# A change to a kernel

A Trainium2 kernel in Tile for eight cores. Each change is traced through the code before it is run; then its result is given, and at the end why.

## The reference

~~~python
import numpy as np
import jax
import jax.numpy as jnp
def _softmax(x, axis=-1):
    return jax.nn.softmax(x, axis=axis)
def _gelu(x):
    return jax.nn.gelu(x, approximate=True)
def _silu(x):
    return jax.nn.silu(x)
def _sigmoid(x):
    return jax.nn.sigmoid(x)
def _layernorm(x, axis=-1, eps=1e-5):
    m = jnp.mean(x, axis=axis, keepdims=True)
    v = jnp.var(x, axis=axis, keepdims=True)
    return (x - m) / jnp.sqrt(v + eps)
def _scatter_add(tgt, idx, src, axis=0):
    return tgt.at[idx].add(src)
def _segment_sum(src, seg, n):
    return jax.ops.segment_sum(src, seg, n)
kernel_name = 'mk_adj_preln_d2_adj_512_86c548'
def setup_float32(seed: int = 0):
    np.random.seed(seed)
    _w = jnp.asarray
    def _rec_inputs():
        import jax
        import jax.numpy as jnp
        _gk = jax.random.key(0)
        x = -0.0003929 + 0.9999 * jax.random.normal(jax.random.fold_in(_gk, 1), (32, 512, 512), jnp.float32)
        _w = (1.0 + jnp.arange(512, dtype=jnp.float32)) ** -0.5
        _w = _w / _w.mean()
        _pij = jnp.clip(0.0078125 * _w[:, None] * _w[None, :], 0.0, 1.0)
        _a = jax.random.uniform(jax.random.fold_in(_gk, 2), (512, 512)) < _pij
        _a = jnp.logical_or(_a, jnp.eye(512, dtype=bool))
        _af = _a.astype(jnp.float32)
        _af = _af * jax.random.uniform(jax.random.fold_in(_gk, 3), (512, 512), jnp.float32, 0.05, 1)
        adj = _af
        return x, adj
    x, adj = _rec_inputs()
    def _L0_gnn_setup():
        import jax, jax.numpy as jnp
        import numpy as np
        B, N, D, O = (8, 4096, 512, 512)
        key = jax.random.key(0)
        k1, k2, k3, k4 = jax.random.split(key, 4)
        x = jax.random.normal(k1, (B, N, D), dtype=jnp.float32)
        adj = jax.random.uniform(k2, (N, N), dtype=jnp.float32)
        weight = jax.random.normal(k3, (D, O), dtype=jnp.float32) * 0.02
        bias = jax.random.normal(k4, (O,), dtype=jnp.float32) * 0.02
        return {'x': x, 'adj': adj, 'weight': weight, 'bias': bias}
    _L0_gnn_all = _L0_gnn_setup()
    _L0_gnn_in = {k: v for k, v in _L0_gnn_all.items() if k in ('weight', 'bias', )}
    del _L0_gnn_all
    def _L1_gnn_setup():
        import jax, jax.numpy as jnp
        import numpy as np
        B, N, D, H = (4, 2048, 512, 8)
        HD = D // H
        key = jax.random.key(0)
        ks = jax.random.split(key, 10)
        x = jax.random.normal(ks[0], (B, N, D), dtype=jnp.float32)
        adj = (jax.random.uniform(ks[1], (N, N)) < 0.1).astype(jnp.float32)
        s = 1.0 / np.sqrt(D)
        Wq = jax.random.normal(ks[2], (D, D), dtype=jnp.float32) * s
        Wk = jax.random.normal(ks[3], (D, D), dtype=jnp.float32) * s
        Wv = jax.random.normal(ks[4], (D, D), dtype=jnp.float32) * s
        Wo = jax.random.normal(ks[5], (D, D), dtype=jnp.float32) * s
        bq = jnp.zeros((D,), jnp.float32)
        bk = jnp.zeros((D,), jnp.float32)
        bv = jnp.zeros((D,), jnp.float32)
        bo = jnp.zeros((D,), jnp.float32)
        return {'x': x, 'adj': adj, 'Wq': Wq, 'bq': bq, 'Wk': Wk, 'bk': bk, 'Wv': Wv, 'bv': bv, 'Wo': Wo, 'bo': bo}
    _L1_gnn_all = _L1_gnn_setup()
    _L1_gnn_in = {k: v for k, v in _L1_gnn_all.items() if k in ('Wq', 'bq', 'Wk', 'bk', 'Wv', 'bv', 'Wo', 'bo', )}
    del _L1_gnn_all
    return {
        "x": x,
        "adj": adj,
        "L0_gnn_weight": _L0_gnn_in["weight"],
        "L0_gnn_bias": _L0_gnn_in["bias"],
        "L1_gnn_Wq": _L1_gnn_in["Wq"],
        "L1_gnn_bq": _L1_gnn_in["bq"],
        "L1_gnn_Wk": _L1_gnn_in["Wk"],
        "L1_gnn_bk": _L1_gnn_in["bk"],
        "L1_gnn_Wv": _L1_gnn_in["Wv"],
        "L1_gnn_bv": _L1_gnn_in["bv"],
        "L1_gnn_Wo": _L1_gnn_in["Wo"],
        "L1_gnn_bo": _L1_gnn_in["bo"],
    }
def reference_float32(x, adj, L0_gnn_weight, L0_gnn_bias, L1_gnn_Wq, L1_gnn_bq, L1_gnn_Wk, L1_gnn_bk, L1_gnn_Wv, L1_gnn_bv, L1_gnn_Wo, L1_gnn_bo):
    import jax
    import jax.numpy as jnp
    def _L0_gnn_ref(x, adj, weight, bias):
        import jax, jax.numpy as jnp
        import numpy as np
        B, N, D, O = (8, 4096, 512, 512)
        y = jnp.einsum('nm,bmd->bnd', adj, x)
        out = jnp.einsum('bnd,do->bno', y, weight) + bias
        return out
    def _L1_gnn_ref(x, adj, Wq, bq, Wk, bk, Wv, bv, Wo, bo):
        import jax, jax.numpy as jnp
        import numpy as np
        B, N, D, H = (4, 2048, 512, 8)
        HD = D // H
        b, n, d = x.shape
        q = (x @ Wq + bq).reshape(b, n, H, HD)
        k = (x @ Wk + bk).reshape(b, n, H, HD)
        v = (x @ Wv + bv).reshape(b, n, H, HD)
        scores = jnp.einsum('bqhd,bkhd->bhqk', q, k) / jnp.sqrt(jnp.float32(HD))
        scores = scores + (1.0 - adj)[None, None, :, :] * -1000000000.0
        attn = jax.nn.softmax(scores, axis=-1)
        out = jnp.einsum('bhqk,bkhd->bqhd', attn, v).reshape(b, n, d)
        return out @ Wo + bo
    h = jnp.maximum(_layernorm(x, axis=-1), 0.0)
    x = x + _L0_gnn_ref(h, adj, L0_gnn_weight, L0_gnn_bias)
    h = jnp.maximum(_layernorm(x, axis=-1), 0.0)
    x = x + _L1_gnn_ref(h, adj, L1_gnn_Wq, L1_gnn_bq, L1_gnn_Wk, L1_gnn_bk, L1_gnn_Wv, L1_gnn_bv, L1_gnn_Wo, L1_gnn_bo)
    return x
def setup_inputs():
    return {k: jnp.asarray(v).astype(jnp.bfloat16) for k, v in setup_float32(0).items()}
def reference(**inputs):
    out = reference_float32(**{k: v.astype(jnp.float32) for k, v in inputs.items()})
    return jax.tree.map(lambda v: v.astype(jnp.bfloat16), out)
~~~

## The kernel

This version passes the check below.

~~~python
from concourse import mybir
from concourse.masks import make_identity
from concourse.kernels.custom_comms.mesh import tile_mesh_allgather_device
FP32 = mybir.dt.float32
BF16 = mybir.dt.bfloat16
ACT = mybir.ActivationFunctionType
ALU = mybir.AluOpType
AX = mybir.AxisListType
P = 128
T = 4
N = 512
H = 8
HD = 64
NB = 4
EPS = 1e-5
def input_shard_spec():
    return {"x": (("core_a", "core_b", "hbm"), None, None)}
def kernel(tc, ins, outs):
    from contextlib import ExitStack
    nc = tc.nc
    x, adj, out = ins["x"], ins["adj"], outs[0]
    with ExitStack() as stack:
        pool = lambda name, bufs, **k: stack.enter_context(tc.tile_pool(name=name, bufs=bufs, **k))
        const = pool("const", 1)
        work = pool("work", 2)
        small = pool("small", 3)
        ppool = pool("pp", 10)
        opool = pool("oo", 2)
        xpool = pool("xx", 3)
        psS = stack.enter_context(tc.psum_pool(name="psS", bufs=2))
        psM = stack.enter_context(tc.psum_pool(name="psM", bufs=2))
        psO = stack.enter_context(tc.psum_pool(name="psO", bufs=2))
        xs = []
        def load_x(b):
            xt = work.tile([P, T, N], BF16, name="xt")
            src = x[b, :, :].rearrange("(t p) d -> p t d", p=P)
            if b == 0:
                for t in range(T):
                    nc.sync.dma_start(out=xt[:, t, :], in_=src[:, t, :])
            else:
                nc.sync.dma_start(out=xt[:], in_=src)
            return xt
        xs.append(load_x(0))
        adj_n = const.tile([P, T, N], BF16, name="adj_n")
        nc.scalar.dma_start(out=adj_n[:], in_=adj[:, :].rearrange("(t p) m -> p t m", p=P))
        W = {}
        def load_w(k, eng):
            w = const.tile([P, T, N], BF16, name="w_" + k)
            eng.dma_start(out=w[:], in_=ins[k][:, :].rearrange("(t p) o -> p t o", p=P))
            W[k] = w
        b0 = const.tile([P, N], BF16, name="b0")
        nc.scalar.dma_start(out=b0[:], in_=ins["L0_gnn_bias"][:].partition_broadcast(P))
        load_w("L0_gnn_weight", nc.scalar)
        load_w("L1_gnn_Wq", nc.sync)
        load_w("L1_gnn_Wk", nc.sync)
        load_w("L1_gnn_Wv", nc.sync)
        load_w("L1_gnn_Wo", nc.sync)
        bo = const.tile([P, N], BF16, name="bo")
        nc.sync.dma_start(out=bo[:], in_=ins["L1_gnn_bo"][:].partition_broadcast(P))
        ident = const.tile([P, P], BF16, name="ident")
        make_identity(nc, ident[:])
        halves = const.tile([P, T], FP32, name="halves")
        nc.gpsimd.memset(halves[:], -0.5)
        pid = nc.sync.partition_id()
        bcol = const.tile([P, 3, T], BF16, name="bcol")
        for i, k in enumerate(("L1_gnn_bq", "L1_gnn_bk", "L1_gnn_bv")):
            nc.gpsimd.dma_start(out=bcol[:, i, :], in_=ins[k][:].rearrange("(t p) -> p t", p=P))
        bcf = const.tile([P, 3, T], FP32, name="bcf")
        adjT = const.tile([P, T, N], BF16, name="adjT")
        def transpose4(dst, src, evac):
            ps = psM.tile([P, T, P], BF16, name="mm")
            for c in range(T):
                nc.tensor.transpose(ps[:, c, :], src[:, c * P : (c + 1) * P], ident[:])
            evac(dst, ps[:])
        for t in range(T):
            transpose4(adjT[:, :, t * P : (t + 1) * P], adj_n[:, t, :], nc.scalar.copy)
        ET = const.tile([P, T, N], BF16, name="ET")
        def make_mask():
            nc.vector.tensor_copy(bcf[:], bcol[:])
            e_n = const.tile([P, T, N], BF16, name="e_n")
            for t in range(T):
                amax = small.tile([P, 1], FP32, name="amax")
                nc.vector.tensor_reduce(out=amax[:], in_=adj_n[:, t, :], axis=AX.X, op=ALU.max)
                nmx = small.tile([P, 1], FP32, name="nmx")
                nc.vector.tensor_scalar(nmx[:], amax[:], -1.0, -1e9, ALU.add, ALU.mult)
                m = work.tile([P, N], FP32, name="m")
                nc.vector.tensor_scalar(m[:], adj_n[:, t, :], -1.0, 1e9, ALU.add, ALU.mult)
                nc.scalar.activation(e_n[:, t, :], m[:], ACT.Exp, bias=nmx[:])
                yield
                transpose4(ET[:, :, t * P : (t + 1) * P], e_n[:, t, :], nc.vector.tensor_copy)
                yield
        bo2 = const.tile([P, N], FP32, name="bo2")
        def make_bo2():
            bvb = const.tile([P, T, P], BF16, name="bvb")
            nc.vector.tensor_copy(bvb[:], bcol[:, 2, :].unsqueeze(2).to_broadcast([P, T, P]))
            ps = psM.tile([P, N], FP32, name="mm")
            for c in range(T):
                nc.tensor.matmul(ps[:], bvb[:, c, :], W["L1_gnn_Wo"][:, c, :], start=c == 0, stop=c == T - 1)
            nc.vector.tensor_tensor(bo2[:], ps[:], bo[:], ALU.add)
        vaug = []
        for i in range(2):
            v = const.tile([P, T, H, HD + 1], BF16, name=f"vaug{i}")
            nc.gpsimd.memset(v[:, :, :, HD : HD + 1], 1.0)
            vaug.append(v)
        def ln_tile(src):
            st = small.tile([P, 6], FP32, name="st", bufs=6)
            mv = small.tile([P, 2], FP32, name="mv", bufs=6)
            nc.vector.bn_stats(st[:], src)
            nc.vector.bn_aggr(mv[:], st[:])
            ve = small.tile([P, 1], FP32, name="ve", bufs=6)
            nc.vector.tensor_scalar(ve[:], mv[:, 1:2], EPS, None, ALU.add)
            rs = small.tile([P, 1], FP32, name="rs", bufs=6)
            nc.gpsimd.tensor_tensor(rs[:], ve[:], halves[:, 0:1], ALU.pow)
            return mv, rs
        def gemm(lhs, rhs, evac, nchunk=T):
            for i in range(nchunk):
                ps = psM.tile([P, N], FP32, name="mm")
                for c in range(T):
                    nc.tensor.matmul(ps[:], lhs(c, i), rhs(c), start=c == 0, stop=c == T - 1)
                evac(i, ps)
                yield
        state = {}
        def ln1(b):
            xt = xs[b]
            h = work.tile([P, T, N], BF16, name="h")
            for t in range(T):
                mv, rs = ln_tile(xt[:, t, :])
                nm = small.tile([P, 1], FP32, name="nm", bufs=6)
                nc.vector.scalar_tensor_tensor(nm[:], mv[:, 0:1], -1.0, rs[:], ALU.mult, ALU.mult)
                nc.scalar.activation(h[:, t, :], xt[:, t, :], ACT.Relu, scale=rs[:], bias=nm[:])
            xb = xpool.tile([P, T, N], FP32, name="x2")
            for t in range(T):
                nc.gpsimd.tensor_tensor(xb[:, t, :], xt[:, t, :], b0[:], ALU.add)
            if b + 1 < NB:
                xs.append(load_x(b + 1))
            return h, xb
        def stageA(b):
            h, xb = state.pop(("ln1", b))
            yT = work.tile([P, T, N], BF16, name="yT")
            yield from gemm(
                lambda c, i: h[:, c, i * P : (i + 1) * P],
                lambda c: adjT[:, c, :],
                lambda i, ps: nc.scalar.copy(yT[:, i, :], ps[:]),
            )
            hn = work.tile([P, T, N], BF16, name="hn")
            def x2_evac(i, ps):
                nc.vector.tensor_tensor(xb[:, i, :], ps[:], xb[:, i, :], ALU.add)
                mv, rs = ln_tile(xb[:, i, :])
                nc.vector.tensor_scalar(hn[:, i, :], xb[:, i, :], mv[:, 0:1], rs[:], ALU.subtract, ALU.mult)
            yield from gemm(
                lambda c, i: yT[:, c, i * P : (i + 1) * P],
                lambda c: W["L0_gnn_weight"][:, c, :],
                x2_evac,
            )
            if b + 1 < NB:
                state["ln1", b + 1] = ln1(b + 1)
            hT = work.tile([P, T, N], BF16, name="hT")
            for t in range(T):
                transpose4(hT[:, :, t * P : (t + 1) * P], hn[:, t, :], lambda d, s: nc.vector.tensor_scalar(d, s, 0.0, None, ALU.max))
                yield
            qk = []
            for j, k in enumerate(("L1_gnn_Wq", "L1_gnn_Wk")):
                z = work.tile([P, T, N], BF16, name="qT" if j == 0 else "kT")
                yield from gemm(
                    lambda c, i: W[k][:, c, i * P : (i + 1) * P],
                    lambda c: hT[:, c, :],
                    lambda i, ps: nc.scalar.activation(z[:, i, :], ps[:], ACT.Identity, bias=bcf[:, j, i : i + 1]),
                )
                qk.append(z)
            v = vaug[b % 2]
            state[b] = (qk[0], qk[1], v, xb)
            yield from gemm(
                lambda c, i: hT[:, c, i * P : (i + 1) * P],
                lambda c: W["L1_gnn_Wv"][:, c, :],
                lambda i, ps: nc.vector.tensor_copy(v[:, i, :, 0:HD], ps[:].rearrange("p (h d) -> p h d", h=H)),
            )
        def scores(b, hp, kt2, pts):
            qT, kT, v, xb = state[b]
            tiles = []
            for kt in (2 * kt2, 2 * kt2 + 1):
                ps = psS.tile([P, 2, N], FP32, name="S")
                for i in range(2):
                    sl = slice(i * HD, (i + 1) * HD)
                    nc.tensor.matmul(ps[:, i, :], kT[sl, hp, kt * P : (kt + 1) * P], qT[sl, hp, :], start=True, stop=True, tile_position=(i * HD, 0))
                tiles.append((kt, ps))
            for kt, ps in tiles:
                pe = work.tile([P, 2, N], BF16, name="pe", bufs=3)
                nc.scalar.activation(pe[:], ps[:], ACT.Exp, scale=0.125)
                pt = ppool.tile([P, 2, N], BF16, name="pt")
                nc.vector.tensor_tensor(pt[:], pe[:], ET[:, kt, :].unsqueeze(1).to_broadcast([P, 2, N]), ALU.mult)
                pts.append(pt)
        def av(b, on, pts, hd):
            v = state[b][2]
            po = psO.tile([P, T, HD + 1], FP32, name="O")
            for qt in range(T):
                for kt in range(T):
                    nc.tensor.matmul(po[:, qt, :], pts[kt][:, hd % 2, qt * P : (qt + 1) * P], v[:, kt, hd, :], start=kt == 0, stop=kt == T - 1)
            ri = small.tile([P, T, 1], FP32, name="ri")
            nc.vector.reciprocal(ri[:], po[:, :, HD : HD + 1])
            nc.vector.tensor_tensor(on[:, :, hd, :], po[:, :, 0:HD], ri[:].to_broadcast([P, T, HD]), ALU.mult)
        def send(b, y, t0, t1):
            n = (t1 - t0) * P * N
            mine = nc.dram_tensor(f"mine{b}_{t0}", [n], BF16)
            every = nc.dram_tensor(f"every{b}_{t0}", [8 * n], BF16)
            nc.sync.dma_start(out=mine[:].rearrange("(t p d) -> p t d", t=t1 - t0, p=P), in_=y[:, t0:t1, :])
            tile_mesh_allgather_device(tc, every[:], mine[:], replica_groups=[list(range(8))])
            nc.sync.dma_start(
                out=out[:, :, :].rearrange("(r b) n d -> b r (n d)", b=NB)[b][:, t0 * P * N : t1 * P * N],
                in_=every[:].rearrange("(r e) -> r e", r=8),
                cond=pid == 0,
            )
        def finish(b, on):
            xb = state[b][3]
            for t in range(T):
                nc.gpsimd.tensor_tensor(xb[:, t, :], xb[:, t, :], bo2[:], ALU.add)
            oT = work.tile([P, T, N], BF16, name="oT")
            for t in range(T):
                transpose4(oT[:, :, t * P : (t + 1) * P], on[:, t, :, :].rearrange("p h d -> p (h d)"), nc.scalar.copy)
                yield
            y = work.tile([P, T, N], BF16, name="y")
            yield from gemm(
                lambda c, i: oT[:, c, i * P : (i + 1) * P],
                lambda c: W["L1_gnn_Wo"][:, c, :],
                lambda i, ps: nc.vector.tensor_tensor(y[:, i, :], ps[:], xb[:, i, :], ALU.add),
            )
            send(b, y, 0, T)
            yield
        def take(g, n):
            for _ in range(n):
                if next(g, 1) is not None:
                    return
        def drain(g):
            for _ in g:
                pass
        nothing = iter(())
        with tc.manual_schedule(engines={mybir.EngineType.PE}):
            mask = make_mask()
            state["ln1", 0] = ln1(0)
            A = stageA(0)
            for _ in range(8):
                take(A, 1)
                take(mask, 1)
            drain(mask)
            make_bo2()
            drain(A)
            prev = None
            F = nothing
            for b in range(NB):
                A = stageA(b + 1) if b + 1 < NB else nothing
                on = opool.tile([P, T, H, HD], BF16, name="on")
                pts = {}
                plan = [(3, 0), (3, 0), (2, 5), (0, 4), (5, 0), (4, 0), (3, 0), (4, 0)]
                for s in range(8):
                    hp, kt2 = s // 2, s % 2
                    scores(b, hp, kt2, pts.setdefault(hp, []))
                    na, nf = plan[s]
                    if s < 2:
                        if prev is not None:
                            av(prev[0], prev[1], prev[2], 6 + s)
                            if s == 1:
                                F = finish(prev[0], prev[1])
                    else:
                        av(b, on, pts[s // 2 - 1], s - 2)
                    take(A, na)
                    take(F, nf)
                drain(A)
                drain(F)
                prev = (b, on, pts[3])
            av(prev[0], prev[1], prev[2], 6)
            av(prev[0], prev[1], prev[2], 7)
            drain(finish(prev[0], prev[1]))
~~~

## The check

Each version is built for the chip and then run in the instruction-level simulator with its race detector on. The run must end, and the outputs must be finite and agree with the reference within bounds. A version can fail by a data race, a semaphore race, a deadlock, NaN or inf, wrong values, a read of memory that it has not written, or a refusal by the build. The simulator fills memory that was never written with NaN and refuses most reads of bytes that still belong to an earlier tile. Tile gives a tile its slot at its first write; tiles of one tag take their slots in the order in which the code first writes them, while other ready work may be reordered; a deadlock over slots is found when the kernel is built. The race detector takes semaphore waits and drains, with what follows from them, as order. Queue order serves between TensorE's matmuls and transposes, except in the row-tile case below; on another engine it does not order a compute instruction's write after an earlier compute instruction's read, whatever the distance. It also counts as data races, when nothing orders them, two engines on one PSUM bank and 32-partition quadrant, reads included; two matmuls from different row tiles of one tiling mode into one bank and quadrant; and two Pool instructions in which different Q7 cores both read or both write the same 16 partitions, the cores being counted from each operand's start partition. A wait on an engine's compute instruction covers its earlier compute instructions. Most reads of SBUF or PSUM bytes last written under another tensor's name are refused, padding included.

## Change 1, to the kernel above

~~~diff
--- before.py
+++ after.py
@@ -42,7 +42,9 @@
             return xt
         xs.append(load_x(0))
         adj_n = const.tile([P, T, N], BF16, name="adj_n")
-        nc.scalar.dma_start(out=adj_n[:], in_=adj[:, :].rearrange("(t p) m -> p t m", p=P))
+        adj_v = adj[:, :].rearrange("(t p) m -> p t m", p=P)
+        nc.scalar.dma_start(out=adj_n[:, 0:2, :], in_=adj_v[:, 0:2, :])
+        nc.scalar.dma_start(out=adj_n[:, 2:4, :], in_=adj_v[:, 2:4, :])
         W = {}
         def load_w(k, eng):
             w = const.tile([P, T, N], BF16, name="w_" + k)
@@ -66,116 +68,140 @@
         for i, k in enumerate(("L1_gnn_bq", "L1_gnn_bk", "L1_gnn_bv")):
             nc.gpsimd.dma_start(out=bcol[:, i, :], in_=ins[k][:].rearrange("(t p) -> p t", p=P))
         bcf = const.tile([P, 3, T], FP32, name="bcf")
+        now = [0.0]
+        pend = []
+        seq = [0]
+        def at(dt, fn):
+            seq[0] += 1
+            pend.append((now[0] + dt, seq[0], fn))
+        def adv(dt):
+            end = now[0] + dt
+            while True:
+                due = [e for e in pend if e[0] <= end]
+                if not due:
+                    break
+                e = min(due, key=lambda e: e[:2])
+                pend.remove(e)
+                now[0] = max(now[0], e[0])
+                e[2]()
+            now[0] = end
+        def flush():
+            while pend:
+                adv(1.0)
         adjT = const.tile([P, T, N], BF16, name="adjT")
-        def transpose4(dst, src, evac):
-            ps = psM.tile([P, T, P], BF16, name="mm")
-            for c in range(T):
-                nc.tensor.transpose(ps[:, c, :], src[:, c * P : (c + 1) * P], ident[:])
-            evac(dst, ps[:])
-        for t in range(T):
-            transpose4(adjT[:, :, t * P : (t + 1) * P], adj_n[:, t, :], nc.scalar.copy)
         ET = const.tile([P, T, N], BF16, name="ET")
-        def make_mask():
-            nc.vector.tensor_copy(bcf[:], bcol[:])
-            e_n = const.tile([P, T, N], BF16, name="e_n")
-            for t in range(T):
-                amax = small.tile([P, 1], FP32, name="amax")
-                nc.vector.tensor_reduce(out=amax[:], in_=adj_n[:, t, :], axis=AX.X, op=ALU.max)
-                nmx = small.tile([P, 1], FP32, name="nmx")
-                nc.vector.tensor_scalar(nmx[:], amax[:], -1.0, -1e9, ALU.add, ALU.mult)
-                m = work.tile([P, N], FP32, name="m")
-                nc.vector.tensor_scalar(m[:], adj_n[:, t, :], -1.0, 1e9, ALU.add, ALU.mult)
-                nc.scalar.activation(e_n[:, t, :], m[:], ACT.Exp, bias=nmx[:])
-                yield
-                transpose4(ET[:, :, t * P : (t + 1) * P], e_n[:, t, :], nc.vector.tensor_copy)
-                yield
         bo2 = const.tile([P, N], FP32, name="bo2")
-        def make_bo2():
-            bvb = const.tile([P, T, P], BF16, name="bvb")
-            nc.vector.tensor_copy(bvb[:], bcol[:, 2, :].unsqueeze(2).to_broadcast([P, T, P]))
-            ps = psM.tile([P, N], FP32, name="mm")
-            for c in range(T):
-                nc.tensor.matmul(ps[:], bvb[:, c, :], W["L1_gnn_Wo"][:, c, :], start=c == 0, stop=c == T - 1)
-            nc.vector.tensor_tensor(bo2[:], ps[:], bo[:], ALU.add)
         vaug = []
         for i in range(2):
             v = const.tile([P, T, H, HD + 1], BF16, name=f"vaug{i}")
             nc.gpsimd.memset(v[:, :, :, HD : HD + 1], 1.0)
             vaug.append(v)
+        def transpose4(dst, src, evac):
+            ps = psM.tile([P, T, P], BF16, name="mm")
+            for c in range(T):
+                nc.tensor.transpose(ps[:, c, :], src[:, c * P : (c + 1) * P], ident[:])
+            adv(0.3)
+            evac(dst, ps[:])
+        def group(lhs, rhs, evac, i):
+            ps = psM.tile([P, N], FP32, name="mm")
+            for c in range(T):
+                nc.tensor.matmul(ps[:], lhs(c, i), rhs(c), start=c == 0, stop=c == T - 1)
+            adv(1.06)
+            evac(i, ps)
+        e_n = const.tile([P, T, N], BF16, name="e_n")
+        def mask_rows(t):
+            amax = small.tile([P, 1], FP32, name="amax")
+            nc.vector.tensor_reduce(out=amax[:], in_=adj_n[:, t, :], axis=AX.X, op=ALU.max)
+            nmx = small.tile([P, 1], FP32, name="nmx")
+            nc.vector.tensor_scalar(nmx[:], amax[:], -1.0, -1e9, ALU.add, ALU.mult)
+            m = work.tile([P, N], FP32, name="m")
+            nc.vector.tensor_scalar(m[:], adj_n[:, t, :], -1.0, 1e9, ALU.add, ALU.mult)
+            at(0.5, lambda: nc.scalar.activation(e_n[:, t, :], m[:], ACT.Exp, bias=nmx[:]))
+        def mask_T(t):
+            transpose4(ET[:, :, t * P : (t + 1) * P], e_n[:, t, :], nc.vector.tensor_copy)
+        def make_bo2():
+            bvb = const.tile([P, T, P], BF16, name="bvb")
+            nc.vector.tensor_copy(bvb[:], bcol[:, 2, :].unsqueeze(2).to_broadcast([P, T, P]))
+            group(
+                lambda c, i: bvb[:, c, :],
+                lambda c: W["L1_gnn_Wo"][:, c, :],
+                lambda i, ps: nc.vector.tensor_tensor(bo2[:], ps[:], bo[:], ALU.add),
+                0,
+            )
         def ln_tile(src):
-            st = small.tile([P, 6], FP32, name="st", bufs=6)
-            mv = small.tile([P, 2], FP32, name="mv", bufs=6)
+            st = small.tile([P, 6], FP32, name="st", bufs=8)
+            mv = small.tile([P, 2], FP32, name="mv", bufs=8)
             nc.vector.bn_stats(st[:], src)
             nc.vector.bn_aggr(mv[:], st[:])
-            ve = small.tile([P, 1], FP32, name="ve", bufs=6)
+            ve = small.tile([P, 1], FP32, name="ve", bufs=8)
             nc.vector.tensor_scalar(ve[:], mv[:, 1:2], EPS, None, ALU.add)
-            rs = small.tile([P, 1], FP32, name="rs", bufs=6)
+            rs = small.tile([P, 1], FP32, name="rs", bufs=8)
             nc.gpsimd.tensor_tensor(rs[:], ve[:], halves[:, 0:1], ALU.pow)
             return mv, rs
-        def gemm(lhs, rhs, evac, nchunk=T):
-            for i in range(nchunk):
-                ps = psM.tile([P, N], FP32, name="mm")
-                for c in range(T):
-                    nc.tensor.matmul(ps[:], lhs(c, i), rhs(c), start=c == 0, stop=c == T - 1)
-                evac(i, ps)
-                yield
-        state = {}
-        def ln1(b):
+        hs, xbs, yTs, hns, hTs, qs, ks, ys, oTs = ({} for _ in range(9))
+        def ln1(b, t):
             xt = xs[b]
-            h = work.tile([P, T, N], BF16, name="h")
-            for t in range(T):
-                mv, rs = ln_tile(xt[:, t, :])
-                nm = small.tile([P, 1], FP32, name="nm", bufs=6)
+            if t == 0:
+                hs[b] = work.tile([P, T, N], BF16, name="h")
+            h = hs[b]
+            mv, rs = ln_tile(xt[:, t, :])
+            def fin():
+                nm = small.tile([P, 1], FP32, name="nm", bufs=8)
                 nc.vector.scalar_tensor_tensor(nm[:], mv[:, 0:1], -1.0, rs[:], ALU.mult, ALU.mult)
                 nc.scalar.activation(h[:, t, :], xt[:, t, :], ACT.Relu, scale=rs[:], bias=nm[:])
-            xb = xpool.tile([P, T, N], FP32, name="x2")
-            for t in range(T):
-                nc.gpsimd.tensor_tensor(xb[:, t, :], xt[:, t, :], b0[:], ALU.add)
+            at(2.0, fin)
+        def add_b0(b):
+            xbs[b] = xpool.tile([P, T, N], FP32, name="x2")
+            for t in range(T):
+                nc.gpsimd.tensor_tensor(xbs[b][:, t, :], xs[b][:, t, :], b0[:], ALU.add)
             if b + 1 < NB:
                 xs.append(load_x(b + 1))
-            return h, xb
-        def stageA(b):
-            h, xb = state.pop(("ln1", b))
-            yT = work.tile([P, T, N], BF16, name="yT")
-            yield from gemm(
-                lambda c, i: h[:, c, i * P : (i + 1) * P],
-                lambda c: adjT[:, c, :],
-                lambda i, ps: nc.scalar.copy(yT[:, i, :], ps[:]),
-            )
-            hn = work.tile([P, T, N], BF16, name="hn")
-            def x2_evac(i, ps):
+        def add_bo2(b):
+            for t in range(T):
+                nc.gpsimd.tensor_tensor(xbs[b][:, t, :], xbs[b][:, t, :], bo2[:], ALU.add)
+        def tile_of(d, b, name):
+            if b not in d:
+                d[b] = work.tile([P, T, N], BF16, name=name)
+            return d[b]
+        def yT_(b, i):
+            yT = tile_of(yTs, b, "yT")
+            h = hs[b]
+            group(lambda c, i: h[:, c, i * P : (i + 1) * P], lambda c: adjT[:, c, :], lambda i, ps: nc.scalar.copy(yT[:, i, :], ps[:]), i)
+        def L0_(b, i):
+            hn = tile_of(hns, b, "hn")
+            xb, yT = xbs[b], yTs[b]
+            def evac(i, ps):
                 nc.vector.tensor_tensor(xb[:, i, :], ps[:], xb[:, i, :], ALU.add)
                 mv, rs = ln_tile(xb[:, i, :])
-                nc.vector.tensor_scalar(hn[:, i, :], xb[:, i, :], mv[:, 0:1], rs[:], ALU.subtract, ALU.mult)
-            yield from gemm(
-                lambda c, i: yT[:, c, i * P : (i + 1) * P],
-                lambda c: W["L0_gnn_weight"][:, c, :],
-                x2_evac,
-            )
-            if b + 1 < NB:
-                state["ln1", b + 1] = ln1(b + 1)
-            hT = work.tile([P, T, N], BF16, name="hT")
-            for t in range(T):
-                transpose4(hT[:, :, t * P : (t + 1) * P], hn[:, t, :], lambda d, s: nc.vector.tensor_scalar(d, s, 0.0, None, ALU.max))
-                yield
-            qk = []
-            for j, k in enumerate(("L1_gnn_Wq", "L1_gnn_Wk")):
-                z = work.tile([P, T, N], BF16, name="qT" if j == 0 else "kT")
-                yield from gemm(
-                    lambda c, i: W[k][:, c, i * P : (i + 1) * P],
-                    lambda c: hT[:, c, :],
-                    lambda i, ps: nc.scalar.activation(z[:, i, :], ps[:], ACT.Identity, bias=bcf[:, j, i : i + 1]),
-                )
-                qk.append(z)
-            v = vaug[b % 2]
-            state[b] = (qk[0], qk[1], v, xb)
-            yield from gemm(
+                at(2.4, lambda: nc.vector.tensor_scalar(hn[:, i, :], xb[:, i, :], mv[:, 0:1], rs[:], ALU.subtract, ALU.mult))
+            group(lambda c, i: yT[:, c, i * P : (i + 1) * P], lambda c: W["L0_gnn_weight"][:, c, :], evac, i)
+        def hT_(b, t):
+            hT = tile_of(hTs, b, "hT")
+            transpose4(hT[:, :, t * P : (t + 1) * P], hns[b][:, t, :], lambda d, s: nc.vector.tensor_scalar(d, s, 0.0, None, ALU.max))
+        def qk_(b, i, j, on_dve):
+            z = tile_of((qs, ks)[j], b, "qT" if j == 0 else "kT")
+            w = W["L1_gnn_Wq" if j == 0 else "L1_gnn_Wk"]
+            hT = hTs[b]
+            def evac(i, ps):
+                if on_dve:
+                    nc.vector.tensor_scalar(z[:, i, :], ps[:], bcf[:, j, i : i + 1], None, ALU.add)
+                else:
+                    nc.scalar.activation(z[:, i, :], ps[:], ACT.Identity, bias=bcf[:, j, i : i + 1])
+            group(lambda c, i: w[:, c, i * P : (i + 1) * P], lambda c: hT[:, c, :], evac, i)
+        def q_(b, i):
+            qk_(b, i, 0, i == 3)
+        def k_(b, i):
+            qk_(b, i, 1, i in (0, 3))
+        def v_(b, i):
+            v, hT = vaug[b % 2], hTs[b]
+            group(
                 lambda c, i: hT[:, c, i * P : (i + 1) * P],
                 lambda c: W["L1_gnn_Wv"][:, c, :],
                 lambda i, ps: nc.vector.tensor_copy(v[:, i, :, 0:HD], ps[:].rearrange("p (h d) -> p h d", h=H)),
+                i,
             )
         def scores(b, hp, kt2, pts):
-            qT, kT, v, xb = state[b]
+            qT, kT = qs[b], ks[b]
             tiles = []
             for kt in (2 * kt2, 2 * kt2 + 1):
                 ps = psS.tile([P, 2, N], FP32, name="S")
@@ -183,22 +209,39 @@
                     sl = slice(i * HD, (i + 1) * HD)
                     nc.tensor.matmul(ps[:, i, :], kT[sl, hp, kt * P : (kt + 1) * P], qT[sl, hp, :], start=True, stop=True, tile_position=(i * HD, 0))
                 tiles.append((kt, ps))
-            for kt, ps in tiles:
+            adv(0.65)
+            for n, (kt, ps) in enumerate(tiles):
                 pe = work.tile([P, 2, N], BF16, name="pe", bufs=3)
                 nc.scalar.activation(pe[:], ps[:], ACT.Exp, scale=0.125)
                 pt = ppool.tile([P, 2, N], BF16, name="pt")
-                nc.vector.tensor_tensor(pt[:], pe[:], ET[:, kt, :].unsqueeze(1).to_broadcast([P, 2, N]), ALU.mult)
                 pts.append(pt)
+                def mult(pe=pe, pt=pt, kt=kt):
+                    nc.vector.tensor_tensor(pt[:], pe[:], ET[:, kt, :].unsqueeze(1).to_broadcast([P, 2, N]), ALU.mult)
+                at(1.2 + 0.95 * n, mult)
         def av(b, on, pts, hd):
-            v = state[b][2]
+            v = vaug[b % 2]
             po = psO.tile([P, T, HD + 1], FP32, name="O")
             for qt in range(T):
                 for kt in range(T):
                     nc.tensor.matmul(po[:, qt, :], pts[kt][:, hd % 2, qt * P : (qt + 1) * P], v[:, kt, hd, :], start=kt == 0, stop=kt == T - 1)
+            adv(0.7)
             ri = small.tile([P, T, 1], FP32, name="ri")
             nc.vector.reciprocal(ri[:], po[:, :, HD : HD + 1])
             nc.vector.tensor_tensor(on[:, :, hd, :], po[:, :, 0:HD], ri[:].to_broadcast([P, T, HD]), ALU.mult)
-        def send(b, y, t0, t1):
+        def oT_(b, t):
+            oT = tile_of(oTs, b, "oT")
+            transpose4(oT[:, :, t * P : (t + 1) * P], ons[b][:, t, :, :].rearrange("p h d -> p (h d)"), nc.scalar.copy)
+        def Wo_(b, i):
+            y = tile_of(ys, b, "y")
+            oT, xb = oTs[b], xbs[b]
+            group(
+                lambda c, i: oT[:, c, i * P : (i + 1) * P],
+                lambda c: W["L1_gnn_Wo"][:, c, :],
+                lambda i, ps: nc.vector.tensor_tensor(y[:, i, :], ps[:], xb[:, i, :], ALU.add),
+                i,
+            )
+        def send(b, t0, t1):
+            y = ys[b]
             n = (t1 - t0) * P * N
             mine = nc.dram_tensor(f"mine{b}_{t0}", [n], BF16)
             every = nc.dram_tensor(f"every{b}_{t0}", [8 * n], BF16)
@@ -209,63 +252,97 @@
                 in_=every[:].rearrange("(r e) -> r e", r=8),
                 cond=pid == 0,
             )
-        def finish(b, on):
-            xb = state[b][3]
-            for t in range(T):
-                nc.gpsimd.tensor_tensor(xb[:, t, :], xb[:, t, :], bo2[:], ALU.add)
-            oT = work.tile([P, T, N], BF16, name="oT")
-            for t in range(T):
-                transpose4(oT[:, :, t * P : (t + 1) * P], on[:, t, :, :].rearrange("p h d -> p (h d)"), nc.scalar.copy)
-                yield
-            y = work.tile([P, T, N], BF16, name="y")
-            yield from gemm(
-                lambda c, i: oT[:, c, i * P : (i + 1) * P],
-                lambda c: W["L1_gnn_Wo"][:, c, :],
-                lambda i, ps: nc.vector.tensor_tensor(y[:, i, :], ps[:], xb[:, i, :], ALU.add),
-            )
-            send(b, y, 0, T)
-            yield
-        def take(g, n):
-            for _ in range(n):
-                if next(g, 1) is not None:
-                    return
-        def drain(g):
-            for _ in g:
-                pass
-        nothing = iter(())
-        with tc.manual_schedule(engines={mybir.EngineType.PE}):
-            mask = make_mask()
-            state["ln1", 0] = ln1(0)
-            A = stageA(0)
-            for _ in range(8):
-                take(A, 1)
-                take(mask, 1)
-            drain(mask)
+        E = mybir.EngineType
+        ons = {}
+        pts = {}
+        with tc.manual_schedule(engines={E.PE, E.DVE, E.Activation, E.Pool}):
+            for t in range(T):
+                ln1(0, t)
+                adv(0.7)
+            for t in range(T):
+                transpose4(adjT[:, :, t * P : (t + 1) * P], adj_n[:, t, :], nc.scalar.copy)
+            adv(2.0)
+            add_b0(0)
+            for i in range(T):
+                yT_(0, i)
+                mask_rows(i)
+            nc.vector.tensor_copy(bcf[:], bcol[:])
+            for i in range(T):
+                L0_(0, i)
+                mask_T(i)
             make_bo2()
-            drain(A)
-            prev = None
-            F = nothing
+            for t in range(T):
+                ln1(1, t)
+                adv(0.3)
+                hT_(0, t)
+            for f in (q_, k_, v_):
+                for i in range(T):
+                    f(0, i)
+            add_b0(1)
+            add_bo2(0)
             for b in range(NB):
-                A = stageA(b + 1) if b + 1 < NB else nothing
-                on = opool.tile([P, T, H, HD], BF16, name="on")
-                pts = {}
-                plan = [(3, 0), (3, 0), (2, 5), (0, 4), (5, 0), (4, 0), (3, 0), (4, 0)]
+                ons[b] = opool.tile([P, T, H, HD], BF16, name="on")
+                n, p = b + 1, b - 1
+                A = n < NB
+                F = p >= 0
                 for s in range(8):
-                    hp, kt2 = s // 2, s % 2
-                    scores(b, hp, kt2, pts.setdefault(hp, []))
-                    na, nf = plan[s]
-                    if s < 2:
-                        if prev is not None:
-                            av(prev[0], prev[1], prev[2], 6 + s)
-                            if s == 1:
-                                F = finish(prev[0], prev[1])
-                    else:
-                        av(b, on, pts[s // 2 - 1], s - 2)
-                    take(A, na)
-                    take(F, nf)
-                drain(A)
-                drain(F)
-                prev = (b, on, pts[3])
-            av(prev[0], prev[1], prev[2], 6)
-            av(prev[0], prev[1], prev[2], 7)
-            drain(finish(prev[0], prev[1]))
+                    scores(b, s // 2, s % 2, pts.setdefault((b, s // 2), []))
+                    if s >= 2:
+                        av(b, ons[b], pts[b, s // 2 - 1], s - 2)
+                    elif F:
+                        av(p, ons[p], pts[p, 3], 6 + s)
+                    if s == 0:
+                        if A:
+                            yT_(n, 0), yT_(n, 1), yT_(n, 2)
+                    elif s == 1:
+                        if A:
+                            yT_(n, 3), L0_(n, 0)
+                    elif s == 2:
+                        if F:
+                            oT_(p, 0), oT_(p, 1)
+                        if A:
+                            L0_(n, 1)
+                        if F:
+                            oT_(p, 2), oT_(p, 3)
+                        if A:
+                            L0_(n, 2)
+                        if F:
+                            Wo_(p, 0)
+                    elif s == 3:
+                        if A:
+                            L0_(n, 3)
+                        if F:
+                            Wo_(p, 1), Wo_(p, 2)
+                        if A:
+                            hT_(n, 0), hT_(n, 1)
+                    elif s == 4:
+                        if F:
+                            Wo_(p, 3)
+                            send(p, 0, T)
+                        if A:
+                            hT_(n, 2), hT_(n, 3), q_(n, 0), q_(n, 1)
+                    elif s == 5:
+                        if A:
+                            if n + 1 < NB:
+                                for t in range(T):
+                                    at(1.0 * t, lambda t=t: ln1(n + 1, t))
+                            q_(n, 2), q_(n, 3), k_(n, 0), k_(n, 1)
+                    elif s == 6:
+                        if A:
+                            k_(n, 2), k_(n, 3), v_(n, 0), v_(n, 1)
+                    elif s == 7:
+                        if A:
+                            v_(n, 2), v_(n, 3)
+                            if n + 1 < NB:
+                                add_b0(n + 1)
+                            add_bo2(n)
+            p = NB - 1
+            flush()
+            av(p, ons[p], pts[p, 3], 6)
+            av(p, ons[p], pts[p, 3], 7)
+            for t in range(T):
+                oT_(p, t)
+            for t in range(T):
+                Wo_(p, t)
+                send(p, t, t + 1)
+            flush()
~~~

### Trace

1. The diff in order.
 - `adj_n` loads in two DMAs, over `[:, 0:2, :]` and `[:, 2:4, :]`.
 - New Python helpers `at`, `adv` and `flush` keep a clock `now` and a list `pend`, so the emission of some instructions is postponed.
 - `transpose4`, `group`, `scores` and `av` advance that clock by 0.3, 1.06, 0.65 and 0.7.
 - Postponed work: the mask Exp (0.5), the `nm`/Relu of `ln1` (2.0), the `hn` write (2.4), the `pt` multiplies (1.2 and 2.15), and at s = 5 the whole `ln1(n + 1, t)` (1.0 * t).
 - `st`, `mv`, `ve`, `rs` and `nm` go to 8 buffers.
 - Some `qk_` evacuations move to VectorE with `bcf` as scalar.
 - The generators become explicit calls per `s`, `add_bo2` moves earlier, and the last batch sends per tile `t`.
 - `manual_schedule` now covers PE, DVE, Activation and Pool.

2. Split load. `adj_v[:, 0:2, :]` and `adj_v[:, 2:4, :]` cover t = 0..3 once each, into disjoint columns of `adj_n`. Both halves are written before the transposes that read them. Nothing is lost here.

3. Operand legality of the new evacuation. `nc.vector.tensor_scalar(z[:, i, :], ps[:], bcf[:, j, i : i + 1], None, ALU.add)` has one PSUM tensor, a [P,1] fp32 scalar in SBUF and a bf16 SBUF output. The Trainium skill's PSUM page limits a VectorE instruction to one PSUM tensor input and does not count pointer scalars. `bcf` is copied from `bcol` before the first `q_`. Legal.

4. PSUM space is unchanged: S takes 2 banks × 2, mm 1 × 2, O (1040 bytes) 1 × 2, eight banks in all. The extra `small` buffers add a few columns per partition, which is small growth.

5. What does postponing mean? `at` stores a function, and the instruction is traced only when a later `adv` reaches its due time. Tile's dependency tracking uses the access history at trace time. A consumer traced before its producer therefore sees no write to wait for; the later write becomes a write after a read. So each postponed producer must fire before its consumer is traced, and the clock has to be run by hand.

6. Prologue, clock from 0. `ln1(0, t)` sets `fin` at 2.0, 2.7, 3.4 and 4.1. After the loop the clock is 2.8, after four transposes 4.0, and after `adv(2.0)` it is 6.0. All `h` rows are traced before `yT_(0, 0)`.
 Mask: `mask_rows(0)` runs at 7.06 with its Exp due 7.56, and the next group reaches 8.12. The last Exp is due 10.74 and `L0_(0, 0)` reaches 11.30. `mask_T(0)` follows, so every `e_n` row precedes its transpose.

7. Prologue `hn`. `L0_(0, i)` evacuates at 11.30, 12.66, 14.02 and 15.38, giving `hn` due times 13.70, 15.06, 16.42 and 17.78. After `mask_T(3)` the clock is 15.68 and after `make_bo2` 16.74. Then each t adds 0.3 and 0.3: `hT_(0, 0)` is traced at 17.04, `hT_(0, 1)` at 17.64, `hT_(0, 2)` at 18.24 and `hT_(0, 3)` at 18.84. `hn` row 3 fired at 17.78. Closed for batch 0.

8. The loop at b = 0: n = 1, `A` true, `F` false. Is `hn` of batch 1 written before `hT_(1, t)`?
 At s = 3: `scores`, `av`, then `L0_(n, 3)`. Call X the clock when its `evac` runs, so `hn[:, 3, :]` is due at X + 2.4. `F` is false, so `Wo_(p, 1), Wo_(p, 2)` add nothing. `hT_(n, 0), hT_(n, 1)` bring X + 0.6.
 At s = 4: `scores` adds 0.65 (X + 1.25) and `av` 0.7 (X + 1.95). `Wo_(p, 3)` is again skipped. `hT_(n, 2)` adds 0.3 (X + 2.25). `hT_(n, 3)` now traces its four `nc.tensor.transpose` calls on `hns[1][:, 3, :]`; `adv` comes only after them. The `hn` write at X + 2.4 has not been traced.

9. Does something else write those bytes? `hn` has two slots: batch 0 takes the first and batch 1 the second. The tile has its slot through rows 0 to 2, written earlier, but row 3 of that slot has had no writer. PE reads it with no dependency on the postponed `tensor_scalar`. That is a read of never-written memory in the simulator. For b = 1 and 2 the two `Wo_` calls add 2.12 before `hT_`, so the fault belongs to b = 0.

10. `pt` before `av`. The second multiply is due 2.15 after the `adv(0.65)` of `scores`. At b = 0, s = 1, two groups give 2.12, and the 0.65 of the next `scores` makes 2.77 before `av`. Enough.
 A middle trip with `F` true has still more work there. The last, b = 3, has `A` false: at s = 1 only `av(p, ...)` adds 0.7, then `scores` at s = 2 adds 0.65, in total 1.35. The first multiply (1.2) is traced and the second (2.15) is not. `av(b, ons[b], pts[b, 0], 0)` then traces matmuls on `pts[3]`, a `pt` tile with no write at all, thus without a slot at that point. At s = 5 to s = 6 the same sum of 1.35 recurs for `pts[3, 2]`. The `flush()` stands only after the loop, too late for these.

11. Remaining places.
 - `at(1.0 * t, lambda t=t: ln1(n + 1, t))` captures `n` late, but the four groups of s = 5 advance 4.24, past the last at 3.0, so `n` still holds.
 - `xs[n + 1]` is loaded by `add_b0(n)` earlier.
 - `x2` has three slots; `add_b0(3)` at b = 1, s = 7 follows `Wo_(0, 3)` at s = 4.
 - `add_bo2(n)` at s = 7 comes after all `hn` reads of `xbs[n]`, so LayerNorm does not see `bo2`.
 - The final sends use distinct names `mine3_0` to `mine3_3`, with n = 128 × 512 each and matching column ranges of `out`.

12. Weighing. Two places trace a consumer before its producer: `hT_(1, 3)` by 0.15 of the clock, and `av` in batch 3 by 0.8. Both are fixed by the Python code on every schedule. The forecast is a read of never-written memory, met either when the unwritten `pt` is handled at build or at the `hn` row in simulation. NaN reported downstream is the nearest alternative, since unwritten memory is NaN-filled; a build refusal or slot deadlock over the unwritten `pt` is less likely.

Verdict before the run: it reads memory that it has not written, or goes out of bounds (chance of passing: 3 in 100).

### Result

The version produced NaN or inf.

~~~text
concourse.bass_interp.WorkerFailure: Worker process crashed during simulation: 1 (exit code 1), 2 (exit code 1), 3 (exit code 1), 4 (exit code 1), 5 (exit code 1), 6 (exit code 1), 7 (exit code 1), 8 (exit code 1)
Worker 1 raised bass_rust.NonfiniteError: mm_778 has 65536 nan elements, 100%
(The other workers' errors are in this exception's `raised`, and on stderr.)
~~~

## Trying a fix

Steps 8 and 9 found it. `mm_778` with 65536 NaN, 100%, matches the 128 × 512 PSUM tile of `hT_(1, 3)`, likely that one. An O tile has 33280 elements. The repair must fire that `hn` write first, and step 10's two `pt` multiplies before their `av` calls.

~~~diff
--- before.py
+++ after.py
@@ -298,4 +298,6 @@
                         if A:
                             yT_(n, 3), L0_(n, 0)
+                        else:
+                            flush()
                     elif s == 2:
                         if F:
@@ -321,4 +323,6 @@
                             send(p, 0, T)
                         if A:
+                            if not F:
+                                adv(0.5)
                             hT_(n, 2), hT_(n, 3), q_(n, 0), q_(n, 1)
                     elif s == 5:
@@ -328,4 +332,6 @@
                                     at(1.0 * t, lambda t=t: ln1(n + 1, t))
                             q_(n, 2), q_(n, 3), k_(n, 0), k_(n, 1)
+                        else:
+                            flush()
                     elif s == 6:
                         if A:
~~~

`hT_(1, 3)` is now traced at X + 2.75, after the write due at X + 2.4. In batch 3 both pending multiplies are traced before `scores` of s = 2 and of s = 6. The added lines only move instructions earlier in the trace, after their own producers. No tile or byte is added. What remains is a fault not yet reached, chiefly in the four final gathers, which the first run never got to. Chance of passing: 86 in 100.

The patched version passed the check.

The run confirms that the three added places suffice in the simulator; the patched version was not run on a chip. None was tested alone. The patch cures the order and gives up a little postponement. "Both pending multiplies" is wrong for s = 1: three are pending, due 2.80, 3.20 and 4.15 from the start of batch 3. The constant `adv(0.5)` leaves 0.35; a wait inside `hT_` and `av` for the traced write would need none.

## Why change 1 failed

The deciding rule is Tile's: dependencies follow the order of tracing, and a write delayed by `at` does not exist for Tile until the clock reaches it. In the passing kernel the `hn` write stood in `x2_evac`, and the `pt` multiply stood in `scores`, each ahead of its readers.

On a chip, not run, nothing would order these transposes after the write of `hn` row 3 either, so `hT` would be built from leftover bytes: harm, and not only an objection of the checker.

The trace in hindsight. Steps 8 and 9 decided it. Recounted, the sums of steps 6, 7, 8 and 10 hold.

Step 12 left open whether the unwritten `pt` would stop the build. The simulation started, so it did not. It also named NaN downstream as the nearest alternative, and that is the form in which the unwritten read was reported.

No message shows the fault of step 10, `av` in batch 3. The patched version removes it with the two `flush()` calls at s = 1 and s = 5.

To carry over. Where a change postpones the tracing of a producer by an estimated time, run the clock by hand to each consumer, above all in the first and last trips, where conditional work that supplied the delay is skipped.
